# A change to a kernel

A Trainium2 kernel in raw Bass. Each change is traced through the code before it is run; then its result is given, and at the end why.

## The inputs

From the reference program:

~~~python
kernel_name = 'mk_macaron_d1_jaxref_r8_1e8380'
~~~

The reference program's inputs, by name, type and shape:

~~~text
L0_attn_x: float32 [32, 256, 128]
L0_attn_in_w1: float32 [512, 128]
L0_attn_conv_w1: float32 [256, 1, 4]
L0_attn_conv_b1: float32 [256]
L0_attn_xp_w1: float32 [40, 256]
L0_attn_dtp_w1: float32 [256, 8]
L0_attn_dtp_b1: float32 [256]
L0_attn_A_log1: float32 [256, 16]
L0_attn_Dvec1: float32 [256]
L0_attn_out_w1: float32 [128, 256]
L0_attn_in_w2: float32 [512, 128]
L0_attn_conv_w2: float32 [256, 1, 4]
L0_attn_conv_b2: float32 [256]
L0_attn_xp_w2: float32 [40, 256]
L0_attn_dtp_w2: float32 [256, 8]
L0_attn_dtp_b2: float32 [256]
L0_attn_A_log2: float32 [256, 16]
L0_attn_Dvec2: float32 [256]
L0_attn_out_w2: float32 [128, 256]
L0_ffn_gate_w: float32 [8, 128]
L0_ffn_wg: float32 [8, 512, 128]
L0_ffn_wu: float32 [8, 512, 128]
L0_ffn_wd: float32 [8, 128, 512]
~~~

## The kernel

This version passes the check below. Parts that the changes do not touch are left out, as marked.

~~~python
from contextlib import ExitStack
import concourse.bass as bass
from concourse import mybir
F32 = mybir.dt.float32
F32R = mybir.dt.float32r
I32 = mybir.dt.int32
U32 = mybir.dt.uint32
ALU = mybir.AluOpType
ACT = mybir.ActivationFunctionType
AX_X = mybir.AxisListType.X
P = 128
DMA = 16
EPS = 1e-5
DVE_PRE = [f"{s}{r}" for r in (0, 1) for s in ("lo", "delta")]
ACT_PRE = [f"{s}{r}" for r in (0, 1) for s in (
    "xc0_", "xc1_", "z0_", "z1_", "hi", "relu0_", "abs0_", "relu1_", "abs1_", "exp", "ln")]
PE_PRE = [f"{s}{r}" for r in (0, 1) for s in (
    "conv0_", "conv1_", "z0_", "z1_", "xdbl", "dt0_", "dt1_")]
# ... lines 19 to 39 stand in the diff
    if isinstance(value, int) and value <= 0:
        return
    eng.wait_ge(sem, value)
def macaron_kernel(nc, x, gateT, wgT, wuT, wdT, inT, xpT, dtpT, chan, outT, ident, tri, e_rank,
                   e_reset, tile_rank, dest, pad, out):
    T, D = x.shape
    L = 256
    NT = T // P
    NP = T // (2 * L)
    E = gateT.shape[1]
    I = wgT.shape[1] // E
    IC = I // P
    DI = inT.shape[2] // 2
    C = DI // P
    NS = 16
    RK = dtpT.shape[1]
    KW = 4
    BC = 2 * NS
    LOW = 2 * BC
    ROWS = LOW + BC + RK
    S = 2
    W = S * L
    G = 4
# ... lines 63 to 72 left out
    with ExitStack() as ctx:
# ... lines 74 to 77 left out
        X = sb("X", [P, NT, D])
        wgu = sb("wgu", [P, 2 * E * I])
        wg_sb, wu_sb = wgu[:, 0:E * I], wgu[:, E * I:2 * E * I]
        wd_sb = sb("wd_sb", [P, E * IC, D])
# ... lines 82 to 90 left out
        id_sb = sb("id_sb", [P, P])
# ... lines 92 to 99 left out
        sel = sb("sel", [ROWS, BC], F32R)
# ... lines 101 to 104 left out
        xn4 = sb("xn4", [P, G, D])
# ... lines 106 to 121 left out
        CW = C * W
        BUF = R * (3 * CW + W) + 3 * CW
        buf = sb("buf", [P, BUF])
        PARTS = 2 * TP + 2 * TP + 4 * I + 4 * I
        with nc.sbuf_tensor("parts", [P, PARTS], F32R) as parts:
# ... lines 127 to 142 left out
        COLS, NB, POOL_B = TILES * HT, 8, 6
# ... lines 144 to 162 left out
        hs = carve(0, R * CW).rearrange("p (b w) -> p b w", b=R)
        hC = carve(R * CW, R * CW).rearrange("p (b w) -> p b w", b=R)
        Cs = carve(2 * R * CW, R * W).rearrange("p (b w) -> p b w", b=R)
        rest = R * (2 * CW + W)
        prod = carve(rest, 2 * CW).rearrange("p (b w) -> p b w", b=2)
        Bs = carve(rest + 2 * CW, 2 * W).rearrange("p (b w) -> p b w", b=2)
        tmp = over[:, R * CW:(R + 1) * CW]
        xnT = carve(rest + 3 * CW, 2 * W).rearrange("p (b s t) -> p b s t", b=2, s=S)
        gat = carve(rest + 4 * CW, CW)
# ... lines 172 to 177 stand in the diff
        zs = [unit[1], unit[5]]
        delta = [unit[2], unit[6]]
# ... lines 180 to 186 stand in the diff
            hot_pe hot_part is_col hot_pool hot_act ids_ready
            stats_done dve_norm act_norm xt_pre vareps_done rstd_done xn_done xt_done xnT_done
            logit_done logits_act route_dve route_pe route_act xin0 xin1 xin2
            xin3 st0 st1 st2 st3 turned_pe xhi_act xlo_dve whi_act wlo_dve gate_pe up_pe
# ... lines 191 to 197 stand in the diff
        def _(sp):
            for dst, src in [(id_sb[:, :], ident), (tri_sb[:, :], tri), (gate_sb[:, :], gateT),
                             (rank_sb[:, :], e_rank), (er_sb[:, :], e_reset), (tn_sb[:, :], tile_rank),
                             (dest_sb[:, :, :], dest)]:
                sp.dma_start(dst, src).then_inc(s["loaded_s"], DMA)
            for j in range(4):
                t0, t1 = j * NT // 4, (j + 1) * NT // 4
                sp.dma_start(X[:, t0:t1, :], x[t0 * P:t1 * P, :].rearrange("(t p) d -> p t d", p=P)
                             ).then_inc(s[f"loaded_x{j}"], DMA)
            def store_tokens(m, g):
                sp.wait_ge(s["xn_done"], m * NG + g + 1)
# ... lines 209 to 212 left out
            sp.wait_ge(s["dtp_zeroed"], 1)
            for dst, src in [(in_sb[:, :, :], inT.rearrange("r p n -> p r n")),
# ... lines 215 to 219 left out
                sp.dma_start(dst, src).then_inc(s["loaded_m"], DMA)
            def outputs_there(m):
                for b in range(4):
                    sp.wait_ge(s[f"st{b}"], (m + 1) * TILES // 4 * HT * DMA)
# ... lines 224 to 226 left out
            sp.dma_start(y_pair[:, :, :, :], y_rows(0)).then_inc(s["y_pair_in"], DMA)
            def load_pair(p):
                sp.wait_ge(s["pair_added"], 2 * p)
                sp.sem_inc(s["fetch_turn"], 1)
                sp.dma_start(y_pair[:, :, :, :], y_rows(p)).then_inc(s["y_pair_in"], DMA)
            def store_rows(u, r):
                sp.wait_ge(s["bc_copied"], u + 1)
                sp.dma_start(rows[r, :, :], bc_out[:, :]).then_inc(s["bc_stored"], DMA)
            def fetch_C(u, r, n):
                if n == 0:
                    sp.wait_ge(s["bc_stored"], (u + 1) * DMA)
                    sp.sem_inc(s["fetch_turn"], 1)
                wait(sp, s["hC_ready"], u * NS + n + 1 - R)
                sp.dma_start(Cs[:, n % R, :], rows[r, NS + n:NS + n + 1, :].broadcast_to([P, W])
# ... lines 241 to 246 stand in the diff
            def pair_rows(p, last):
                for r in range(2):
                    u = p * 2 + r
                    for n in range(NS):
                        if n + FETCH_C < NS:
# ... lines 252 to 259 stand in the diff
                            store_rows(u + 1, 1 - r)
            store_rows(0, 0)
# ... lines 262 to 267 stand in the diff
            pair_rows(NP - 1, True)
# ... lines 269 to 274 stand in the diff
            for g in range(NG + 3):
                if g < NG:
                    if g >= 4:
                        sp.wait_ge(s["comb_done"], g - 3)
                    sp.dma_start(y_in[:, g % 4, :, :, :], y_rows(g)).then_inc(s[f"y_in{g % 4}"], DMA)
                if g >= 3:
                    h = g - 3
                    sp.wait_ge(s["comb_done"], h + 1)
                    sp.dma_start(out[h * G * P:(h + 1) * G * P, :].rearrange("(t p) d -> p t d", p=P),
                                 X[:, h * G:(h + 1) * G, :]).then_inc(s["stored"], DMA)
            sp.wait_ge(s["stored"], NG * DMA)
        @block.gpsimd
        def _(pool):
# ... lines 288 to 291 left out
            def moe(m):
# ... lines 293 to 297 left out
                for k in range(NBATCH):
                    pool.wait_ge(s["is_col"], m * NBATCH + k + 1)
                    wait(pool, s["hot_pe"], m * NBATCH + k - 1)
                    pool.tensor_tensor(hot_col[:, k % 2, 0:POOL_B, :], is_col[:, k % 2, 0:POOL_B, :],
                                       dest1[:, k * NB:k * NB + POOL_B].unsqueeze(2).broadcast_to([P, POOL_B, COLS]),
                                       ALU.mult).then_inc(s["hot_pool"], 1)
# ... lines 304 to 329 left out
            def rstd(p):
                pool.wait_ge(s["dve_norm"], done(DVE_NORM, "aggr", p))
                pool.sem_inc(s["rstd_turn"], 1)
                pool.tensor_scalar(ve[:, 0:G], MV[:, :, 1], EPS, None, ALU.add).then_inc(s["vareps_pre"], 1)
                pool.wait_ge(s["vareps_pre"], p + 1)
                pool.tensor_tensor(rs[:, 0:G], ve[:, 0:G], half[:, 0:G], ALU.pow).then_inc(s["rstd_pre"], 1)
            def product(p, r, n):
                u = p * 2 + r
                j = POOL_UNITS.index(n)
                turn = pool_before(u, n)
                pool.wait_ge(s[f"B_in{j % 2}"], (u * (len(POOL_UNITS) // 2) + j // 2 + 1) * DMA)
                if j >= 2:
                    pool.wait_ge(s["scan_done1"], u * NS + POOL_UNITS[j - 2] + 1)
                else:
                    wait(pool, s["scan_done1"], (u - 1) * NS + POOL_UNITS[j - 2] + 1)
                pool.wait_ge(s["du_done"], u + 1)
                pool.tensor_tensor(prod[:, j % 2, :].rearrange("p (c w) -> p c w", c=C),
                                   du[r].rearrange("p (c w) -> p c w", c=C),
                                   Bs[:, j % 2, :].unsqueeze(1).broadcast_to([P, C, W]),
                                   ALU.mult).then_inc(s["pool_mul_done"], 1)
            def times_C(p, r, n):
                u = p * 2 + r
                N = u * NS + n
                b = n % R
                pool.wait_ge(s["scan_done1"], N + 1)
                pool.wait_ge(s[f"C_in{b}"], (u * (NS // R) + n // R + 1) * DMA)
                wait(pool, s["y_done"], N + 1 - R)
                pool.tensor_tensor(hC[:, b, :].rearrange("p (c w) -> p c w", c=C),
                                   hs[:, b, :].rearrange("p (c w) -> p c w", c=C),
                                   Cs[:, b, :].unsqueeze(1).broadcast_to([P, C, W]),
                                   ALU.mult).then_inc(s["hC_ready"], 1)
# ... lines 361 to 375 left out
            def combine(p, k):
# ... lines 377 to 379 left out
                xt = X[:, bass.ds(p * G, G), :]
                pool.tensor_tensor(xt, xt, y_pair[:, :, k, :], ALU.add).then_inc(s["pair_added"], 1)
            def size_times_input(p, r):
                pool.wait_ge(s["dve_pre"], done(DVE_PRE, f"delta{r}", p))
                pool.tensor_tensor(du[r], delta[r], xc[r], ALU.mult).then_inc(s["du_done"], 1)
# ... lines 385 to 394 left out
        def _(dve):
# ... lines 396 to 408 left out
            def moe(m):
# ... lines 410 to 413 left out
                def moments(j):
# ... lines 415 to 428 left out
                    V.tensor_scalar(ve[:, q], ve[:, q], EPS, None, ALU.add).then_inc(s["vareps_done"], 1)
# ... lines 430 to 530 left out
                def low_w(i, q, e):
# ... lines 532 to 537 left out
                    V.tensor_copy(wd_e[:, q, :].rearrange("p (c d) -> p c d", d=D),
                                  wd_sb[:, bass.ds(e * IC, IC), :]).then_inc(s["wlo_dve"], 1)
                def hidden(i, b, h):
# ... lines 541 to 544 left out
                    V.tensor_tensor(hid[:, b, h * 2 * TP:(h + 1) * 2 * TP], sg[:, h, :], bank[2 + h][:, :],
                                    ALU.mult).then_inc(s["hid_dve"], 1)
                def four(k):
                    for q in range(4):
# ... lines 549 to 551 left out
                            e = expert_of(i + 1)
                            low_x(i + 1, (q + 1) % 2)
                        if more:
# ... lines 555 to 561 stand in the diff
                with dve.Fori(1, TILES // 4 - 1) as k:
                    four(k)
                four(TILES // 4 - 1)
            def combine(g, rows):
                for k in range(2):
                    for t in range(G):
                        xt = X[:, bass.ds(g * G + t, 1), :].rearrange("p t d -> p (t d)")
                        ins = V.scalar_tensor_tensor(out=xt, in0=rows[:, t, k, :], scalar=wt[:, k, bass.ds(g * G + t, 1)],
                                                     in1=xt, op0=ALU.mult, op1=ALU.add)
# ... lines 571 to 589 left out
            V.tensor_scalar(negA[:, :, :, :], negA[:, :, :, :], -1.0, None, ALU.mult).then_inc(s["negA_done"], 1)
# ... lines 591 to 599 left out
            def layernorm(p):
                wait(dve, s["act_norm"], done(ACT_NORM, "xn", p - 1))
# ... lines 602 to 606 left out
                dve.wait_ge(s["dve_norm"], done(DVE_NORM, "stats", p))
# ... lines 608 to 611 left out
            def mean_shift(p):
                dve.wait_ge(s["rstd_pre"], p + 1)
                dve.wait_ge(s["dve_norm"], done(DVE_NORM, "aggr", p))
                V.scalar_tensor_tensor(out=shift[:, :], in0=MV[:, :, 0], scalar=-1.0, in1=rs[:, 0:G],
                                       op0=ALU.mult, op1=ALU.mult).then_inc(s["dve_norm"], 1)
            def split_lo(p, r):
                dve.wait_ge(s["act_pre"], done(ACT_PRE, f"hi{r}", p))
                V.tensor_tensor(BCs[r][LOW:ROWS, :], bank[6][LOW:ROWS, :], BCs[r][LOW:ROWS, :].bitcast(F32),
                                ALU.subtract).then_inc(s["dve_pre"], 1)
            def step_size(p, r):
                dve.wait_ge(s["act_pre"], done(ACT_PRE, f"ln{r}", p))
                V.tensor_tensor(delta[r], delta[r], pairs[3][:, :], ALU.add).then_inc(s["dve_pre"], 1)
            def post_residual(u, p, r):
                dve.wait_ge(s["pe_post"], u + 1)
                xp4 = X[:, bass.ds(p * G, G), :]
                V.tensor_tensor(xp4, xp4, bank[7].rearrange("p (t d) -> p t d", t=G),
                                ALU.add).then_inc(s["res_done"], 1)
            def gate(u, r):
                dve.wait_ge(s["y_done"], (u + 1) * NS)
                wait(dve, s["pe_post"], u)
                for c in range(C):
                    ins = V.tensor_tensor(gat[:, c * W:(c + 1) * W], bank[4 + c], zs[r][:, c * W:(c + 1) * W], ALU.mult)
                ins.then_inc(s["gated"], 1)
            def product(p, r, n):
                u = p * 2 + r
                N = u * NS + n
                if n == 0:
                    dve.wait_ge(s["du_done"], u + 1)
# ... lines 640 to 646 stand in the diff
                b = n % R
                wait(dve, s["hC_ready"], N + 1 - R)
                if on_pool(n):
                    turn = pool_before(u, n)
                    dve.wait_ge(s["pool_mul_done"], turn + 1)
                    for c in range(C):
                        dve.wait_ge(s[f"dP_ready{c}"], turn + 1)
                        for q in range(S):
                            w = slice(c * W + q * L, c * W + (q + 1) * L)
                            ins = V.tensor_tensor_scan(hs[:, b, w], bank[c][:, q * L:(q + 1) * L],
# ... lines 657 to 669 stand in the diff
                    pv, rv = (p, 1) if r == 0 else (p + 1, 0)
                    prep = not (last and r == 1)
                    for n in range(NS):
                        scan(p, r, n)
                        if n == DVE_AT["gate"] and not (first and r == 0):
                            gate(u - 1, 1 - r)
# ... lines 676 to 682 stand in the diff
                                post_residual(u - 1, p - 1 if r == 0 else p, 1 - r)
                        if not prep:
                            continue
                        if n == DVE_AT["lo"]:
                            split_lo(pv, rv)
                        if n == DVE_AT["size"]:
                            step_size(pv, rv)
                        if r == 0 and not last:
# ... lines 691 to 704 left out
            dve.wait_ge(s["hC_ready"], 2 * NP * NS)
# ... lines 706 to 714 left out
        def _(act):
            A = nc.scalar
            def moe(m):
                def evacuate(g):
                    act.wait_ge(s["xt_done"], m * NG + g + 1)
                    wait(act, s["logit_done"], m * NG + g - 1)
                    A.activation(xnTr[:, g % 2, :], bank[g % 2], ACT.Copy).then_inc(s["xnT_done"], 1)
                def copy_logits(g):
                    act.wait_ge(s["logit_done"], m * NG + g + 1)
                    A.activation(LG[:, g * G:(g + 1) * G, :],
                                 bank[4 + g % 2][:, 0:G * E].rearrange("p (t e) -> p t e", e=E),
                                 ACT.Copy).then_inc(s["logits_act"], 1)
                evacuate(0)
                if m == 0:
                    for dst, src in [(wg_sb, wgT), (wu_sb, wuT), (wd_sb[:, :, :], wdT)]:
                        act.dma_start(dst, src).then_inc(s["loaded_w"], DMA)
# ... lines 731 to 735 left out
                A.activation(SLf[:, 1, :], SLf[:, 0, :], ACT.Exp).then_inc(s["route_act"], 1)
                NBATCH = 2 * NT // NB
                for k in range(NBATCH):
                    act.wait_ge(s["is_col"], m * NBATCH + k + 1)
                    wait(act, s["hot_pe"], m * NBATCH + k - 1)
                    for j in range(POOL_B, NB):
                        ins = A.activation(hot_col[:, k % 2, j, :], is_col[:, k % 2, j, :], ACT.Copy,
                                           scale=dest1[:, k * NB + j:k * NB + j + 1])
                    ins.then_inc(s["hot_act"], 1)
                act.wait_ge(s["experts_done"], m + 1)
                def high_x(i, b):
                    act.wait_ge(s["turned_pe"], m * TILES + i + 1)
                    wait(act, s["up_pe"], 2 * (m * TILES + i) - 2)
                    A.activation(x_hi[:, b, :], bank[6][:, 0:TP], ACT.Copy).then_inc(s["xhi_act"], 1)
# ... lines 750 to 757 left out
                def silu(i, h):
# ... lines 759 to 761 left out
                    A.activation(sg[:, h, :], bank[h][:, :], ACT.Silu).then_inc(s["silu_act"], 1)
                def copy_out(i, q, k):
                    act.wait_ge(s["down_pe"], m * TILES + i + 1)
                    wait(act, s[f"st{q}"], (m * (TILES // 4) + k) * HT * DMA)
                    A.activation(yo[:, q, :, :], bank[7][:, 0:HT * D].rearrange("p (h d) -> p h d", h=HT),
                                 ACT.Copy).then_inc(s["yo_act"], 1)
                def four(k):
                    for q in range(4):
# ... lines 770 to 773 left out
                            high_x(i + 1, (q + 1) % 2)
                            high_w(i + 1, (q + 1) % 2, e)
                        silu(i, 0)
# ... lines 777 to 783 stand in the diff
                with act.Fori(1, TILES // 4 - 1) as k:
                    four(k)
                four(TILES // 4 - 1)
# ... lines 787 to 789 left out
            A.activation(negA[:, :, :, :], ch[:, :, :, ALOG:ALOG + NS], ACT.Exp).then_inc(s["expA_done"], 1)
# ... lines 791 to 793 left out
            def normalise(p):
                act.wait_ge(s["dve_norm"], done(DVE_NORM, "shift", p))
                wait(act, s["xt_pre"], p)
                for t in range(G):
                    ins = A.activation(xn4[:, t, :], X[:, bass.ds(p * G + t, 1), :].rearrange("p t d -> p (t d)"),
                                       ACT.Identity, bias=shift[:, t:t + 1], scale=rs[:, t:t + 1])
                ins.then_inc(s["act_norm"], 1)
            def scale_outputs(p):
                act.wait_ge(s["y_pair_in"], (p + 1) * DMA)
                for t in range(G):
                    for k in range(2):
                        ins = A.activation(y_pair[:, t, k, :], y_pair[:, t, k, :], ACT.Copy,
                                           scale=wt[:, k, p * G + t:p * G + t + 1])
                ins.then_inc(s["y_scaled"], 1)
# ... lines 808 to 814 stand in the diff
                for c in range(C):
                    act.wait_ge(s["pe_pre"], done(PE_PRE, f"conv{c}_{r}", p))
                    step(A.activation(xc[r][:, c * W:(c + 1) * W], bank[6 + c], ACT.Silu, bias=ch[:, r, c, CB:CB + 1]))
                if not isinstance(p, int) or 2 * p + r >= 2:
                    act.wait_ge(s["gated"], 2 * p + r - 1)
                for c in range(C):
                    act.wait_ge(s["pe_pre"], done(PE_PRE, f"z{c}_{r}", p))
                    step(A.activation(zs[r][:, c * W:(c + 1) * W], bank[6 + c], ACT.Silu))
                A.preload_act_table_set("natural_log_exp_and_others")
            def split_hi(p, r):
                act.wait_ge(s["pe_pre"], done(PE_PRE, f"xdbl{r}", p))
                step(A.activation(BCs[r][:, :], bank[6][0:ROWS, :], ACT.Copy))
                wait(act, s["bc_stored"], (p * 2 + r) * DMA)
                A.activation(bc_out[:, :], bank[6][0:BC, :], ACT.Copy).then_inc(s["bc_copied"], 1)
            def softplus_parts(p, r):
                for c, bk in ((0, bank[6]), (1, bank[7])):
                    act.wait_ge(s["pe_pre"], done(PE_PRE, f"dt{c}_{r}", p))
# ... lines 832 to 835 left out
            def log1pexp(p, r):
                act.wait_ge(s["act_pre"], done(ACT_PRE, f"abs1_{r}", p))
                step(A.activation(tmp, tmp, ACT.Exp, scale=-1.0))
                act.wait_ge(s["act_pre"], done(ACT_PRE, f"exp{r}", p))
                step(A.activation(pairs[3][:, :], tmp, ACT.Ln, bias=1.0))
            def decay(p, r, n):
                u = p * 2 + r
                wait(act, s["scan_done1"], u * NS + n + 1 - R)
                if n == 0:
                    act.wait_ge(s["dve_pre"], done(DVE_PRE, f"delta{r}", p))
                for c in range(C):
                    ins = A.activation(dA[:, n % R, c, :, 1:],
                                       delta[r][:, c * W:(c + 1) * W].rearrange("p (s t) -> p s t", s=S)[:, :, 1:],
# ... lines 849 to 860 stand in the diff
                        if n + DECAY_LEAD < NS:
                            if not on_pool(n + DECAY_LEAD):
                                decay(p, r, n + DECAY_LEAD)
                        elif prep:
# ... lines 865 to 872 stand in the diff
                            split_hi(pv, rv)
                        if n == ACT_AT["parts"]:
                            softplus_parts(pv, rv)
                        if n == ACT_AT["ln"]:
                            log1pexp(pv, rv)
                        if r == 1 and n == ACT_AT["scale"] and p + 2 < NP:
                            scale_outputs(p + 2)
                        if r == 0 and not last:
                            if n == ACT_AT["xn"]:
                                normalise(p + 1)
                            if n == ACT_AT["xnT"]:
# ... lines 884 to 886 left out
            normT(0)
            silus(0, 0)
            split_hi(0, 0)
# ... lines 890 to 895 stand in the diff
            for p in range(1, NP - 1):
                pair(p, False, False)
            pair(NP - 1, False, True)
# ... lines 899 to 901 left out
        def _(pe):
            M = nc.tensor
            pe.wait_ge(s["loaded_s"], 7 * DMA)
            pe.wait_ge(s["consts"], 2)
            def moe(m):
                def turn(g):
# ... lines 908 to 931 left out
                M.matmul(bank[6][:, 0:E * NT], tri_sb[:, :], flat, start=True, stop=True).then_inc(s["route_pe"], 1)
                M.matmul(bank[7][:, 0:E * NT], ones_sb[:, :], flat, start=True, stop=True).then_inc(s["route_pe"], 1)
                NBATCH = 2 * NT // NB
                for k in range(NBATCH):
                    pe.wait_ge(s["hot_part"], m * NBATCH + k + 1)
                    pe.wait_ge(s["hot_pool"], m * NBATCH + k + 1)
                    pe.wait_ge(s["hot_act"], m * NBATCH + k + 1)
                    for j in range(NB):
                        ins = M.matmul(bank[4][:, 0:COLS], hot_part[:, k % 2, j, :], hot_col[:, k % 2, j, :],
# ... lines 941 to 947 stand in the diff
                    for h in range(HT):
                        ins = M.transpose(bank[6][:, h * P:(h + 1) * P], xin[:, q, h, 0:D], id_sb[:, :])
                    ins.then_inc(s["turned_pe"], 1)
                def product(bk, b, at):
                    for c in range(2):
                        cols = slice(at + c * P, at + (c + 1) * P)
                        for j, (w, xx) in enumerate(((w_hi, x_hi), (w_hi, x_lo), (w_lo, x_hi))):
                            ins = M.matmul(bk[:, c * TP:(c + 1) * TP], w[:, b, cols],
# ... lines 956 to 996 left out
            def turn_norm(p):
                pe.wait_ge(s["act_norm"], done(ACT_NORM, "xn", p))
# ... lines 999 to 1005 stand in the diff
                    pe.wait_ge(s["act_norm"], done(ACT_NORM, "xnTrev", p))
                    if r == 1:
# ... lines 1008 to 1013 stand in the diff
                                   start=(j == 0), stop=(j == KW - 1), skip_group_check=True)
                if half == 1:
                    ins.then_inc(s["pe_pre"], 1)
            def project_z(p, r):
                for c in range(C):
                    pe.wait_ge(s["act_pre"], done(ACT_PRE, f"xc{c}_{r}", p))
                    M.matmul(bank[6 + c], in_sb[:, r, DI + c * P:DI + (c + 1) * P],
                             xnT[:, r, :, :].rearrange("p s t -> p (s t)"),
                             start=True, stop=True).then_inc(s["pe_pre"], 1)
            def project_x(p, r):
                pe.wait_ge(s["act_pre"], done(ACT_PRE, f"z0_{r}", p))
# ... lines 1025 to 1028 left out
            def project_dt(p, r):
                pe.wait_ge(s["dve_pre"], done(DVE_PRE, f"lo{r}", p))
                pe.wait_ge(s["bc_copied"], p * 2 + r + 1)
                pe.wait_ge(s["act_pre"], done(ACT_PRE, f"z1_{r}", p))
# ... lines 1033 to 1038 left out
            def project_out(u, r, after):
                pe.wait_ge(s["gated"], u + 1)
                after()
                for t in range(G):
                    for c in range(C):
                        ins = M.matmul(bank[7][:, t * D:(t + 1) * D], gat[:, c * W + t * P:c * W + (t + 1) * P],
                                       out_sb[:, r, c, :], start=(c == 0), stop=(c == C - 1))
                ins.then_inc(s["pe_post"], 1)
            def spread(p, r, n):
# ... lines 1048 to 1055 stand in the diff
                if n == 0:
                    wait(pe, s["gated"], p * 2 + r)
                    for c in range(C):
                        M.matmul(bank[4 + c], skip_sb[:, r, c, :], xc[r][:, c * W:(c + 1) * W],
                                 start=True, stop=False, skip_group_check=True)
                pe.wait_ge(s["hC_ready"], N + 1)
                for c in range(C):
                    ins = M.matmul(bank[4 + c], id_sb[:, :], hC[:, n % R, c * W:(c + 1) * W],
                                   start=False, stop=(n == NS - 1), skip_group_check=True)
                ins.then_inc(s["y_done"], 1)
            def sums(p, r, n, first):
                if n >= SUM_LAG:
# ... lines 1068 to 1086 stand in the diff
                            if n == PE_AT["z"]:
                                project_z(pv, rv)
                            if n == PE_AT["xdbl"]:
                                project_x(pv, rv)
                            if n == PE_AT["dt"]:
                                project_dt(pv, rv)
                        if n == PE_AT["out"] and not (first and r == 0):
                            project_out(u - 1, 1 - r, lambda: pe.wait_ge(
                                s["act_pre"], done(ACT_PRE, f"z1_{rv}", pv)) if prep else None)
                        if n == PE_AT["xt"] and r == 0 and not last:
# ... lines 1097 to 1102 stand in the diff
                         start=True, stop=True).then_inc(s["taps_spread"], 1)
            pe.wait_ge(s["taps_ready"], 1)
            turn_norm(0)
            for k in range(2 * C):
                convolve(0, 0, k // 2, k % 2)
# ... lines 1108 to 1115 stand in the diff
                pair(p, False, False)
            pair(NP - 1, False, True)
            for n in range(NS - SUM_LAG, NS):
# ... lines 1119 to 1123 left out
def kernel(**inputs):
# ... lines 1125 to 1129 left out
    T, D = x.shape[0] * x.shape[1], x.shape[2]
    wg, wu, wd = a["ffn_wg"], a["ffn_wu"], a["ffn_wd"]
    E, I, _ = wg.shape
    NT, IC = T // P, I // P
    NS, RK = a["attn_A_log1"].shape[1], a["attn_dtp_w1"].shape[1]
    DI = a["attn_A_log1"].shape[0]
    C = DI // P
# ... lines 1137 to 1179 left out
~~~

## The check

Each version is built for the chip and then run in the instruction-level simulator with its race detector on. The run must end, and the outputs must be finite and agree with the reference within bounds. A version can fail by a data race, a semaphore race, a deadlock, NaN or inf, wrong values, a read of memory that it has not written, or a refusal by the build. The simulator fills memory that was never written with NaN and refuses most reads of bytes that still belong to an earlier tile. The race detector takes semaphore waits and drains, with what follows from them, as order. Queue order serves between TensorE's matmuls and transposes, except in the row-tile case below; on another engine it does not order a compute instruction's write after an earlier compute instruction's read, whatever the distance. It also counts as data races, when nothing orders them, two engines on one PSUM bank and 32-partition quadrant, reads included; two matmuls from different row tiles of one tiling mode into one bank and quadrant; and two Pool instructions in which different Q7 cores both read or both write the same 16 partitions, the cores being counted from each operand's start partition. A wait on an engine's compute instruction covers its earlier compute instructions. Most reads of SBUF or PSUM bytes last written under another tensor's name are refused, padding included.

## Change 1, to the kernel above

~~~diff
--- before.py
+++ after.py
@@ -19,21 +19,42 @@
 DVE_NORM = ["stats", "aggr", "shift"]
 ACT_NORM = ["xn", "xnT", "xnTrev"]
 DVE_AT = {"gate": 2, "stats": 5, "lo": 8, "res": 8, "shift": 9, "size": 12}
-POOL_AT = {"first": 0, "second": 1, "rstd": 7, "du": 13}
-ACT_AT = {"silus": 4, "hi": 7, "parts": 10, "ln": 11, "xn": 12, "scale": 13, "xnT": 15}
-PE_AT = {"conv": 0, "z": 5, "xdbl": 6, "out": 7, "dt": 9, "xt": 13}
+POOL_AT = {"first": 1, "second": 2, "rstd": 7, "du": 13}
+ACT_AT = {"duT": 1, "silus": 4, "hi": 7, "parts": 10, "ln": 11, "xn": 12, "scale": 13, "BT": 14, "xnT": 15}
+PE_AT = {"conv": 0, "z": 5, "xdbl": 6, "out": 7, "dt": 9, "xt": 13, "BT": 14}
 SP_AT = {"pair": 3, "rows": 9}
 NSTATE = 16
-POOL_UNITS = (5, 8, 11, 14)
-MUL_LEAD, SPREAD_LEAD, FETCH_C, FETCH_B, DECAY_LEAD, SUM_LAG = 3, 2, 3, 5, 3, 2
+POOL_UNITS = (3, 6, 9, 12)
+TURN_UNITS = (5, 8, 10, 14, 15)
+VECTOR_UNITS = tuple(n for n in range(NSTATE) if n not in POOL_UNITS + TURN_UNITS)
+MUL_LEAD, FETCH_C, FETCH_B, DECAY_LEAD, TURN_LEAD, SUM_LAG = 3, 3, 5, 3, 2, 2
 def pool_before(u, n):
     whole, part = divmod(n, NSTATE)
     return (u + whole) * len(POOL_UNITS) + sum(m < part for m in POOL_UNITS)
 def on_pool(n):
     return n % NSTATE in POOL_UNITS
+def on_turn(n):
+    return n % NSTATE in TURN_UNITS
+def on_vector(n):
+    return n % NSTATE in VECTOR_UNITS
 def vector_before(u, n):
     whole, part = divmod(n, NSTATE)
-    return (u + whole) * (NSTATE - len(POOL_UNITS)) + sum(m not in POOL_UNITS for m in range(part))
+    return (u + whole) * len(VECTOR_UNITS) + sum(m < part for m in VECTOR_UNITS)
+def turn_before(u, n):
+    whole, part = divmod(n, NSTATE)
+    return (u + whole) * len(TURN_UNITS) + sum(m < part for m in TURN_UNITS)
+def decays_before(u, n):
+    return vector_before(u, n) + turn_before(u, n)
+def spread_lead(n):
+    return 1 if on_vector(n - 1) else 2
+def first_bank(n):
+    n = n % NSTATE
+    return 3 if n in TURN_UNITS and n - 1 not in TURN_UNITS else 0
+def last_in_first_bank(N):
+    before = N - 1
+    while before >= 0 and first_bank(before) != first_bank(N):
+        before -= 1
+    return before + 1
 def done(steps, name, turn):
     return turn * len(steps) + steps.index(name) + 1
 def wait(eng, sem, value):
@@ -172,6 +193,10 @@
         assert rest + 5 * CW + 2 * KW * DI == BUF and 14256 + TILES * E <= BUF - 2 * KW * DI
         tapW = carve(BUF - 2 * KW * DI, 2 * KW * DI).rearrange("p (r j d) -> p r j d", r=2, j=KW)
         tap_diag = carve(BUF - 2 * KW * DI, 2 * KW * DI).rearrange("p (k j d) -> p k j d", k=2 * C, j=KW)
+        wd_flat = wd_sb[:, :, :].rearrange("p k d -> p (k d)")
+        duT = wd_flat[:, 0:CW].rearrange("p (t c d) -> p t c d", t=G, c=C)
+        bT = wd_flat[:, CW:3 * CW].rearrange("p (b t c d) -> p b t c d", b=2, t=G, c=C)
+        BT = wd_flat[:, 3 * CW:3 * CW + G * BC]
         BCs = [sb(f"BCs{r}", [ROWS, W], F32R) for r in (0, 1)]
         bc_out = sb("bc_out", [BC, W])
         xc = [unit[0], unit[4]]
@@ -180,7 +205,7 @@
         du = [unit[3], unit[7]]
         pairs = [ctx.enter_context(nc.psum_tensor(f"bank{2 * i}_{2 * i + 1}", [P, 1024], F32)) for i in range(4)]
         bank = [pairs[i // 2][:, (i % 2) * 512:(i % 2 + 1) * 512] for i in range(8)]
-        B_bank = bank[2:4]
+        B_bank = bank[2]
         names = """
             fetch_turn rstd_turn out_turn aggr_turn loaded_x0 loaded_x1 loaded_x2 loaded_x3 loaded_s loaded_m
             loaded_w pad_in y_pair_in y_scaled y_in0 y_in1 y_in2 y_in3 consts xn_stored0 xn_stored1 xn_stored2 xn_stored3 iota_done
@@ -191,7 +216,8 @@
             silu_act hid_dve down_pe yo_act comb_done comb_first stored diff_done mask_done slots_done
             experts_done expA_done pair_added dtp_zeroed diag_ready taps_spread taps_ready skip_ready gated du_done dve_pre
             act_pre pe_pre vareps_pre rstd_pre res_done pe_post negA_done bcB_ready bc_copied bc_stored C_in0 C_in1 C_in2 C_in3 B_in0 B_in1 dA_ready
-            dP_ready0 dP_ready1 mul_done pool_mul_done scan_done0 scan_done1 hC_ready y_done""".split()
+            dP_ready0 dP_ready1 mul_done pool_mul_done scan_done0 scan_done1 hC_ready y_done
+            duT_pe duT_act BT_pe BT_act bT_ready bT_turned0 bT_turned1""".split()
         s = {n: sem(n) for n in names}
         block = ctx.enter_context(nc.Block())
         @block.sync
@@ -241,6 +267,7 @@
                              ).then_inc(s[f"C_in{n % R}"], DMA)
             def fetch_B(u, r, n):
                 j = POOL_UNITS.index(n)
+                sp.wait_ge(s["bc_stored"], (u + 1) * DMA)
                 wait(sp, s["pool_mul_done"], pool_before(u, n) - 1)
                 sp.dma_start(Bs[:, j % 2, :], rows[r, n:n + 1, :].broadcast_to([P, W])
                              ).then_inc(s[f"B_in{j % 2}"], DMA)
@@ -252,8 +279,11 @@
                             fetch_C(u, r, n + FETCH_C)
                         elif not (last and r == 1):
                             fetch_C(u + 1, 1 - r, n + FETCH_C - NS)
-                        if n + FETCH_B < NS and on_pool(n + FETCH_B):
-                            fetch_B(u, r, n + FETCH_B)
+                        if n + FETCH_B < NS:
+                            if on_pool(n + FETCH_B):
+                                fetch_B(u, r, n + FETCH_B)
+                        elif on_pool(n + FETCH_B) and not (last and r == 1):
+                            fetch_B(u + 1, 1 - r, n + FETCH_B - NS)
                         if n == SP_AT["pair"] and r == 0 and not (last or isinstance(p, int) and p == NP - 2):
                             load_pair(p + 2)
                         if n == SP_AT["rows"] and not (last and r == 1):
@@ -262,6 +292,9 @@
             load_pair(1)
             for n in range(FETCH_C):
                 fetch_C(0, 0, n)
+            for n in range(FETCH_B):
+                if on_pool(n):
+                    fetch_B(0, 0, n)
             pair_rows(0, False)
             for p in range(1, NP - 1):
                 pair_rows(p, False)
@@ -269,6 +302,7 @@
             sp.wait_ge(s["gated"], 2 * NP)
             sp.dma_start(wg_sb, wgT).then_inc(s["loaded_w"], DMA)
             sp.dma_start(wu_sb, wuT).then_inc(s["loaded_w"], DMA)
+            sp.dma_start(wd_sb[:, :, :], wdT).then_inc(s["loaded_w"], DMA)
             for g in range(NG):
                 store_tokens(1, g)
             outputs_there(1)
@@ -555,7 +589,7 @@
                             low_w(i + 1, (q + 1) % 4, e)
                         hidden(i, q % 2, 0)
                         hidden(i, q % 2, 1)
-                dve.wait_ge(s["loaded_w"], (3 + 2 * m) * DMA)
+                dve.wait_ge(s["loaded_w"], (3 + 3 * m) * DMA)
                 low_x(0, 0)
                 low_w(0, 0, expert_of(0))
                 four(0)
@@ -640,7 +674,7 @@
                 dve.wait_ge(s["bcB_ready"], vector_before(u, n) + 1)
                 for c in range(C):
                     wait(dve, s[f"scan_done{c}"], N)
-                    V.tensor_tensor(bank[c], du[r][:, c * W:(c + 1) * W], B_bank[vector_before(0, n) % 2], ALU.mult).then_inc(s["mul_done"], 1)
+                    V.tensor_tensor(bank[c], du[r][:, c * W:(c + 1) * W], B_bank, ALU.mult).then_inc(s["mul_done"], 1)
             def scan(p, r, n):
                 u = p * 2 + r
                 N = u * NS + n
@@ -657,13 +691,15 @@
                                                        prod[:, POOL_UNITS.index(n) % 2, w], 0.0, ALU.mult, ALU.add)
                         ins.then_inc(s[f"scan_done{c}"], 1)
                 else:
-                    turn = vector_before(u, n)
-                    dve.wait_ge(s["dA_ready"], turn + 1)
+                    dve.wait_ge(s["dA_ready"], decays_before(u, n) + 1)
                     for c in range(C):
                         w = slice(c * W, (c + 1) * W)
-                        dve.wait_ge(s["mul_done"], 2 * turn + c + 1)
+                        if on_turn(n):
+                            dve.wait_ge(s[f"bT_turned{c}"], turn_before(u, n) + 1)
+                        else:
+                            dve.wait_ge(s["mul_done"], 2 * vector_before(u, n) + c + 1)
                         V.tensor_tensor_scan(hs[:, b, w], dA[:, b, c, :, :].rearrange("p s t -> p (s t)"),
-                                             bank[c], 0.0, ALU.mult, ALU.add).then_inc(s[f"scan_done{c}"], 1)
+                                             bank[c or first_bank(n)], 0.0, ALU.mult, ALU.add).then_inc(s[f"scan_done{c}"], 1)
             def pair(p, first, last):
                 for r in range(2):
                     u = p * 2 + r
@@ -676,7 +712,7 @@
                         if n == NS - 1:
                             if prep:
                                 product(pv, rv, 0)
-                        elif not on_pool(n + 1):
+                        elif on_vector(n + 1):
                             product(p, r, n + 1)
                         if not (first and r == 0):
                             if n == DVE_AT["res"]:
@@ -777,7 +813,7 @@
                         if not (isinstance(i, int) and i == 0):
                             copy_out(i - 1, (q - 1) % 4, k if q else k - 1)
                         silu(i, 1)
-                act.wait_ge(s["loaded_w"], (3 + 2 * m) * DMA)
+                act.wait_ge(s["loaded_w"], (3 + 3 * m) * DMA)
                 high_x(0, 0)
                 high_w(0, 0, expert_of(0))
                 four(0)
@@ -808,7 +844,7 @@
             def normT(p):
                 act.wait_ge(s["xt_pre"], p + 1)
                 wait(act, s["pe_pre"], done(PE_PRE, "z1_1", p - 1))
-                src = bank[7].rearrange("p (s t) -> p s t", s=S)
+                src = bank[6].rearrange("p (s t) -> p s t", s=S)
                 A.activation(xnT[:, 0, :, :], src, ACT.Copy).then_inc(s["act_norm"], 1)
                 A.activation(xnT[:, 1, :, ::-1], src, ACT.Copy).then_inc(s["act_norm"], 1)
             def silus(p, r):
@@ -849,12 +885,31 @@
                                        ACT.Exp, scale=negA[:, r, c, n:n + 1])
                 ins.then_inc(s["dA_ready"], 1)
             def decay_to_bank(p, r, n):
+                N = p * 2 * NS + r * NS + n
                 for c in range(C):
-                    act.wait_ge(s[f"scan_done{c}"], p * 2 * NS + r * NS + n)
+                    act.wait_ge(s[f"scan_done{c}"], N if c else last_in_first_bank(N))
                     A.activation(bank[c], delta[r][:, c * W:(c + 1) * W], ACT.Exp,
                                  scale=negA[:, r, c, n:n + 1]).then_inc(s[f"dP_ready{c}"], 1)
+            def copy_BT(u):
+                act.wait_ge(s["BT_pe"], u + 1)
+                A.activation(BT, bank[7][:, 0:G * BC], ACT.Copy).then_inc(s["BT_act"], 1)
+            def copy_duT(u, c):
+                act.wait_ge(s["duT_pe"], 2 * u + c + 1)
+                A.activation(duT[:, :, c, :], bank[7].rearrange("p (t d) -> p t d", t=G), ACT.Copy
+                             ).then_inc(s["duT_act"], 1)
+            def scale_duT(u, n):
+                k = turn_before(u, n)
+                act.wait_ge(s["BT_act"], u + 1)
+                act.wait_ge(s["duT_act"], 2 * (u + 1))
+                for c in range(C):
+                    wait(act, s[f"bT_turned{c}"], k - 1)
+                for t in range(G):
+                    ins = A.activation(bT[:, k % 2, t, :, :], duT[:, t, :, :], ACT.Copy,
+                                       scale=BT[:, t * BC + n:t * BC + n + 1])
+                ins.then_inc(s["bT_ready"], 1)
             def pair(p, first, last):
                 for r in range(2):
+                    u = p * 2 + r
                     pv, rv = (p, 1) if r == 0 else (p + 1, 0)
                     prep = not (last and r == 1)
                     for n in range(NS):
@@ -865,8 +920,15 @@
                             decay(pv, rv, n + DECAY_LEAD - NS)
                         if n + 1 < NS and on_pool(n + 1):
                             decay_to_bank(p, r, n + 1)
+                        if n == ACT_AT["duT"]:
+                            for c in range(C):
+                                copy_duT(u, c)
+                        if n + TURN_LEAD < NS and on_turn(n + TURN_LEAD):
+                            scale_duT(u, n + TURN_LEAD)
                         if not prep:
                             continue
+                        if n == ACT_AT["BT"]:
+                            copy_BT(u + 1)
                         if n == ACT_AT["silus"]:
                             silus(pv, rv)
                         if n == ACT_AT["hi"]:
@@ -890,6 +952,7 @@
             softplus_parts(0, 0)
             log1pexp(0, 0)
             scale_outputs(1)
+            copy_BT(0)
             for n in range(DECAY_LEAD):
                 decay(0, 0, n)
             pair(0, True, False)
@@ -941,7 +1004,7 @@
                                        start=(k == 0 and j == 0), stop=(k == NBATCH - 1 and j == NB - 1))
                     ins.then_inc(s["hot_pe"], 1)
                 pe.wait_ge(s["experts_done"], m + 1)
-                pe.wait_ge(s["loaded_w"], (3 + 2 * m) * DMA)
+                pe.wait_ge(s["loaded_w"], (3 + 3 * m) * DMA)
                 def turn_slots(i, q, k):
                     pe.wait_ge(s[f"xin{q}"], (m * (TILES // 4) + k + 1) * HT * DMA)
                     wait(pe, s["xlo_dve"], m * TILES + i)
@@ -999,7 +1062,7 @@
                 if not (isinstance(p, int) and p == 0):
                     pe.wait_ge(s["dve_pre"], done(DVE_PRE, "delta1", p - 1))
                 for t in range(G):
-                    ins = M.transpose(bank[7][:, t * P:(t + 1) * P], xn4[:, t, :], id_sb[:, :])
+                    ins = M.transpose(bank[6][:, t * P:(t + 1) * P], xn4[:, t, :], id_sb[:, :])
                 ins.then_inc(s["xt_pre"], 1)
             def convolve(p, r, c, half):
                 if half == 0:
@@ -1008,6 +1071,8 @@
                         pe.wait_ge(s["dve_pre"], done(DVE_PRE, "delta0", p))
                     elif not (isinstance(p, int) and p == 0):
                         pe.wait_ge(s["dve_pre"], done(DVE_PRE, "delta1", p - 1))
+                    if c == 1:
+                        wait(pe, s["duT_act"], 2 * (p * 2 + r))
                 acc = bank[6 + c].rearrange("p (s t) -> p s t", s=S)
                 for j in (2 * half, 2 * half + 1):
                     ins = M.matmul(acc[:, :, j:], tapW[:, r, KW - 1 - j, c * P:(c + 1) * P], xnT[:, r, :, 0:L - j],
@@ -1048,8 +1113,8 @@
                 turn = vector_before(p * 2 + r, n)
                 if n == 0:
                     pe.wait_ge(s["dve_pre"], done(DVE_PRE, f"lo{r}", p))
-                wait(pe, s["mul_done"], 2 * (turn - 1))
-                M.matmul(B_bank[vector_before(0, n) % 2], sel[:, n:n + 1].broadcast_to([ROWS, P]), BCs[r][:, :],
+                wait(pe, s["mul_done"], 2 * turn)
+                M.matmul(B_bank, sel[:, n:n + 1].broadcast_to([ROWS, P]), BCs[r][:, :],
                          start=True, stop=True).then_inc(s["bcB_ready"], 1)
             def sum_states(p, r, n):
                 N = p * 2 * NS + r * NS + n
@@ -1068,19 +1133,48 @@
                     sum_states(p, r, n - SUM_LAG)
                 elif not (first and r == 0):
                     sum_states(p if r else p - 1, 1 - r, n - SUM_LAG + NS)
+            def turn_B(p, r):
+                u = p * 2 + r
+                pe.wait_ge(s["dve_pre"], done(DVE_PRE, f"delta{r}", p))
+                pe.wait_ge(s["bc_copied"], u + 1)
+                for t in range(G):
+                    ins = M.transpose(bank[7][:, t * BC:(t + 1) * BC], bc_out[:, t * P:(t + 1) * P], id_sb[0:BC, 0:BC])
+                ins.then_inc(s["BT_pe"], 1)
+            def turn_du(u, r, c):
+                pe.wait_ge(s["du_done"], u + 1)
+                pe.wait_ge(s["BT_act"], u + 1)
+                wait(pe, s["duT_act"], 2 * u + c)
+                for t in range(G):
+                    ins = M.transpose(bank[7][:, t * P:(t + 1) * P], du[r][:, c * W + t * P:c * W + (t + 1) * P],
+                                      id_sb[:, :])
+                ins.then_inc(s["duT_pe"], 1)
+            def turn_back(u, n, c):
+                N = u * NS + n
+                k = turn_before(u, n)
+                pe.wait_ge(s["bT_ready"], k + 1)
+                wait(pe, s[f"scan_done{c}"], N if c else last_in_first_bank(N))
+                for t in range(G):
+                    ins = M.transpose(bank[c or first_bank(n)][:, t * P:(t + 1) * P], bT[:, k % 2, t, c, :], id_sb[:, :])
+                ins.then_inc(s[f"bT_turned{c}"], 1)
             def pair(p, first, last):
                 for r in range(2):
                     u = p * 2 + r
                     pv, rv = (p, 1) if r == 0 else (p + 1, 0)
                     prep = not (last and r == 1)
                     for n in range(NS):
-                        if n + SPREAD_LEAD < NS:
-                            if not on_pool(n + SPREAD_LEAD):
-                                spread(p, r, n + SPREAD_LEAD)
-                        elif prep:
-                            spread(pv, rv, n + SPREAD_LEAD - NS)
+                        for m in (n + 1, n + 2):
+                            if on_vector(m) and m - spread_lead(m) == n:
+                                if m < NS:
+                                    spread(p, r, m)
+                                elif prep:
+                                    spread(pv, rv, m - NS)
+                        turns = n + 1 < NS and on_turn(n + 1)
+                        if turns:
+                            turn_back(u, n + 1, 0)
                         if n != SUM_LAG:
                             sums(p, r, n, first)
+                        if turns:
+                            turn_back(u, n + 1, 1)
                         if prep:
                             if 0 <= n - PE_AT["conv"] < 2 * C:
                                 convolve(pv, rv, (n - PE_AT["conv"]) // 2, (n - PE_AT["conv"]) % 2)
@@ -1097,6 +1191,10 @@
                             turn_norm(p + 1)
                         if n == SUM_LAG:
                             sums(p, r, n, first)
+                        if n < C:
+                            turn_du(u, r, n)
+                        if prep and n == PE_AT["BT"]:
+                            turn_B(pv, rv)
             pe.wait_ge(s["diag_ready"], 1)
             for k in range(2 * C):
                 M.matmul(bank[k], ones_sb[:, :], tap_diag[:, k, :, :].rearrange("p j d -> p (j d)"),
@@ -1108,8 +1206,8 @@
             project_z(0, 0)
             project_x(0, 0)
             project_dt(0, 0)
-            for n in range(SPREAD_LEAD):
-                spread(0, 0, n)
+            turn_B(0, 0)
+            spread(0, 0, 0)
             pe.wait_ge(s["skip_ready"], 1)
             pair(0, True, False)
             for p in range(1, NP - 1):
~~~

### Trace

1. Hunks, in order.
   - Tables: `POOL_UNITS` becomes (3,6,9,12), `TURN_UNITS` is (5,8,10,14,15), and the vector units are (0,1,2,4,7,11,13). New helpers include `spread_lead`, `first_bank` and `last_in_first_bank`.
   - `duT`, `bT` and `BT` are views of `wd_sb`; `B_bank` is bank 2 alone; seven semaphores are added.
   - SP: `fetch_B` waits on `bc_stored`, crosses the unit edge and gains a prologue. `wdT` is reloaded, and the `loaded_w` waits become `3 + 3 * m`.
   - DVE: the product reads one B bank; the scan reads `bank[c or first_bank(n)]`.
   - ACT: `normT` reads bank 6; `decay_to_bank` waits change; `copy_BT`, `copy_duT` and `scale_duT` are new.
   - PE: `turn_norm` uses bank 6; there is a wait in `convolve`, new spread timing, and `turn_B`, `turn_du`, `turn_back`.

2. Do the views fit? G*D fills a bank, so D=128. W=512, C=2, CW=1024. The parts need 3*1024+4*32 = 3200 fp32 values. Eight units of 1024 in `wgu` suggest 2*E*I=8192, so E*I=4096 and `wd_sb` holds E*IC*D=4096. The definition of `unit` is not printed. On that reading they fit, and every access stays under the name `wd_sb`.

3. Can the first `BT` write race with expert reads of `wd_sb`? `copy_BT(0)` waits `BT_pe`, whose producer waits `delta0`. That follows DVE's earlier `low_w` and, through `act_pre`, ACT's earlier `high_w`. It is ordered.

4. Does the reload race with turning? SP waits `gated` 2*NP. The last `gate` waits `y_done` (u+1)*NS, which follows `hC_ready`, `scan_done` and `bT_turned`; those cover the PE reads of `bT` and ACT's reads of `duT` and `BT`. Three loads then bring `loaded_w` from 48 to 96, which matches `(3 + 3 * m) * DMA` at m=1 on all three engines.

5. First-bank map: units 5, 8, 10 and 14 use bank 3. Unit 15 uses bank 0, since 14 is also a turn unit. For unit 15, `last_in_first_bank` walks past 14 and returns the count through 13. Bank 0 last held 13's product, so `turn_back(u,15,0)` is safe while 14 is scanned in bank 3. For pool unit 6 it returns the count through 4, and 5 sat in bank 3. Unit 5 looks back to the previous unit's 14; for u=0 it returns 0 and `wait` skips, with PE already past `taps_ready`. Bank 1 always waits for N. Vector products wait `scan_done{c}` N, so the product for next unit's 0 follows scan 15.

6. Spread timing. Unit 1 has lead 1 and spreads at n=0; 2 at n=1; 4 at n=2; 7 at n=5; 11 at n=9; 13 at n=11; the next 0 (m=16, lead 2) at n=14. Each once, in ascending order. `wait(pe, s["mul_done"], 2 * turn)` means both products of every earlier vector unit have read bank 2. For m=16 that includes 13, whose product DVE issues at n=12. The single bank is safe.

7. Decay counts. Decays are issued for every non-pool unit in order, three ahead. Across the edge come 0, 1, 2, none on Pool. `decays_before` is vector plus turn units, so unit 5 of u=0 has 4+0=4 before it and waits 5: units 0,1,2,4,5. Correct.

8. `bT` slots. `scale_duT` k waits `bT_turned{c}` for k-1, so turn k-2, the same slot's last, is read. Five turns per unit keep global parity through `turn_before`. With unit 15 of u=0, k=4 and the wait is 3, so turn 2 is done.

9. `BT` and `duT` overwrite: does `copy_BT(u+1)` at ACT n=14 follow the read by `scale_duT(u,15)` at n=13? Queue order on ACT alone would not count. It waits `BT_pe`; PE issues `turn_B` at the end of n=14, after `turn_back(u,15,*)` waited for that scale's `bT_ready`. Ordered. `copy_duT(u+1)` waits `duT_pe`, behind PE's `BT_act` wait, which covers every earlier scale.

10. `bc_out`: `split_hi` for the next unit overwrites it at ACT n=7. It waits for the store, and ACT has already passed `copy_BT`, which waited for the transpose that read it. The line `act.wait_ge(s["BT_pe"], u + 1)` closes this.

11. Bank 7 through a unit. `turn_B` waits delta, so `step_size` has read `pairs[3]`. `turn_du` c=0 waits `BT_act`; c=1 waits `duT_act` 2u+1. `convolve` c=1 starts at n=2, waiting `duT_act` 2(u+1). In the last unit `after` is empty: may `project_out` at n=7 overwrite a bank ACT still copies? PE n=4 waited `bT_ready` of unit 5, whose scale waited `duT_act` 2(u+1). Ordered. The early transposes precede the bank's accumulation, so no open group loses its written bits.

12. Bank 6: `turn_norm(p+1)` at n=13 waits `delta1` of p; `convolve` c=0 waits `xnTrev`, after `normT` read it. Its accumulation halves fall at n=0 and 1, clear of `turn_norm`.

13. Fetches: B for next unit's 3 is issued at SP n=14, after `store_rows` at n=9. For slot turn t, `pool_before(u, n) - 1` is t-1 completed products, which includes t-2. The prologue issues only 3; then 6 at n=1, 9 at n=4, 12 at n=7. `B_in` has one DMA in flight per slot.

14. Deadlock? PE n=1 turns c=1 after ACT's c=0 copy; ACT n=1 has only decay 4 before it, needing scan 0. PE n=4 needs scale 5 from ACT n=3 and scan 4, whose spread was at n=2 and decay at ACT n=1. ACT n=4 `silus` waits z from PE n=5, reachable because scale 5 is already out. PE n=7 needs scale 8 (ACT n=6) and scan 7, with decay at ACT n=4 and spread at PE n=5. PE n=9 needs scale 10 (ACT n=8) and scan 9, whose dP is from ACT n=8. PE n=14 needs scale 15 (ACT n=13) and scan 14. ACT n=14 waits for that PE step, which needs nothing later from ACT. Pool's pair loop is left out; unit 3 with lead 3 lands at n=0, and combines at 1 and 2 precede SP n=3's `load_pair`. No cycle shows.

15. Values. `duT[tok,t,c,d]` is du transposed. `BT[:, t*BC+n]` is B for that token, as the B rows come first in `rows[r, n]`. The back transpose restores channel by token. The 32-partition input uses a 32x32 identity. All transposes are fp32 into PSUM, and the scan has one PSUM operand. The result equals du times B.

16. Weighing: no fault stands in the printed lines. The riskiest new access is the rewrite of `BT` and `duT` across units, closed by `turn_back(u,15,*)` waiting `bT_ready` before `turn_B` on PE. Remaining doubt lies in the unprinted Pool loop and `unit` definitions. The forecast is a pass.

Verdict before the run: it passes the check (chance of passing: 82 in 100).

### Result

The version passed the check. It also gave the right result on a Trainium2 chip.

## Why change 1 passed

A near version failed with a data race:

~~~text
RaceCondition: Single-core race (core 0)
READ(wd_sb) without proper synchronization with prior op WRITE(wd_sb) which is Activation instruction #546, but this READ is only synchronized with Activation instructions through #545.
Prior Instruction I-15061 : ACT Activation wait:S[duT_pe]>=2 out=[dt.float32@wd_sb_set+128:[[4096, 128], [256, 4], [1, 128]]] in=[dt.float32@bank6_7_set+512:[[1024, 128], [1, 512]], 0, 1, 0] func=ActivationFunctionType.Copy  update:S[duT_act]++1
[cut]
~~~

From that version to this one:

~~~diff
--- before.py
+++ after.py
@@ -900,4 +900,6 @@
             def scale_duT(u, n):
                 k = turn_before(u, n)
+                act.wait_ge(s["BT_act"], u + 1)
+                act.wait_ge(s["duT_act"], 2 * (u + 1))
                 for c in range(C):
                     wait(act, s[f"bT_turned{c}"], k - 1)
~~~

The easiest place to break is the short chain on ACT alone. `copy_duT` writes `duT` at unit step 1. `scale_duT` reads it back from step 3 on, and also takes its scale operand from `BT`, which `copy_BT` wrote on the same engine. The rule, from the check and the message, is that ACT's queue order does not order a read after an earlier write of the same bytes. The Trainium skill's Vector engine page also measured stale reads of this sort on trn2, among them a ScalarE accumulator output used as the next op's `scale`.

Two lines supply the order: `act.wait_ge(s["BT_act"], u + 1)` and `act.wait_ge(s["duT_act"], 2 * (u + 1))`.

The near version lacks both. Its message names the prior write: `wait:S[duT_pe]>=2`, source `bank6_7_set+512`, output `wd_sb_set+128` in steps of 256. That is the c=1 copy of u=0. The read was synchronised only through #545, one instruction short. The message does not print the reader; it is likely the first `scale_duT`, which reads both channel halves. With `duT_act` awaited to 2, both copies are complete. A version without the `BT_act` wait alone was not run; by the check's rule the `duT_act` wait covers `copy_BT` too, since it is an earlier ACT instruction than both copies. This version passed the check and gave the right result on the chip.

The trace in hindsight. The forecast was right. Step 9 did most of the work, with "Queue order on ACT alone would not count", but it applied this to `BT` and `duT` being overwritten across units. The read after write inside one unit, where the near version failed, was never asked as its own question; step 11 cites the `duT_act` wait only to protect bank 7. Step 2 guessed the size of `wd_sb` from `unit`; the message's row of 4096 confirms it, and 3200 fits. Step 14 rested on the left-out Pool loop, and steps 2 and 16 on the unprinted `unit`; the pass settles for this run that the Pool loop neither hangs nor races.

To carry over. When a change makes ACT write a scratch tile and later read it as input or as a scale operand, look for a wait that covers every partial write, such as one on the writer's own semaphore with the full count, or an explicit drain, before the first read.
